# A change to a kernel

A Trainium2 kernel in raw Bass. Each change is traced through the code before it is run; then its result is given, and at the end why.

## The inputs

From the reference program:

~~~python
kernel_name = 'mk_audio_tower_d1_tok_aud1d768_r4_2fd6ad'
~~~

The reference program's inputs, by name, type and shape:

~~~text
x: float32 [64, 4000]
L0_tok_conv_w0: float32 [128, 1, 10]
L0_tok_ln_g0: float32 [128]
L0_tok_ln_b0: float32 [128]
L0_tok_conv_w1: float32 [128, 128, 3]
L0_tok_ln_g1: float32 [128]
L0_tok_ln_b1: float32 [128]
L0_tok_conv_w2: float32 [128, 128, 3]
L0_tok_ln_g2: float32 [128]
L0_tok_ln_b2: float32 [128]
L0_tok_conv_w3: float32 [128, 128, 3]
L0_tok_ln_g3: float32 [128]
L0_tok_ln_b3: float32 [128]
L0_tok_conv_w4: float32 [128, 128, 3]
L0_tok_ln_g4: float32 [128]
L0_tok_ln_b4: float32 [128]
L0_tok_conv_w5: float32 [128, 128, 2]
L0_tok_ln_g5: float32 [128]
L0_tok_ln_b5: float32 [128]
L0_tok_conv_w6: float32 [128, 128, 2]
L0_tok_ln_g6: float32 [128]
L0_tok_ln_b6: float32 [128]
L0_tok_fln_g: float32 [128]
L0_tok_fln_b: float32 [128]
L0_tok_proj_w: float32 [128, 192]
L0_tok_proj_b: float32 [192]
L0_attn_Wq: float32 [192, 192]
L0_attn_bq: float32 [192]
L0_attn_Wk: float32 [192, 192]
L0_attn_bk: float32 [192]
L0_attn_Wv: float32 [192, 192]
L0_attn_bv: float32 [192]
L0_attn_Wo: float32 [192, 192]
L0_attn_bo: float32 [192]
L0_ffn_router_w: float32 [192, 8]
L0_ffn_w_gate: float32 [8, 192, 192]
L0_ffn_w_up: float32 [8, 192, 192]
L0_ffn_w_down: float32 [8, 192, 192]
L0_ffn_ws_gate: float32 [192, 768]
L0_ffn_ws_up: float32 [192, 768]
L0_ffn_ws_down: float32 [768, 192]
L0_ffn_sg_w: float32 [192, 1]
L0_ffn_sg_b: float32 [1]
~~~

## The kernel

This version passes the check below. Parts that the changes do not touch are left out, as marked.

~~~python
from contextlib import ExitStack
from typing import NamedTuple
import concourse.bass as bass
import numpy as np
from concourse import mybir
F32 = mybir.dt.float32
BF16 = mybir.dt.bfloat16
ALU = mybir.AluOpType
ACT = mybir.ActivationFunctionType
AX = mybir.AxisListType
P = 128
CLIPS, SAMPLES, FRAMES = 64, 4000, 12
TAPS0, STRIDE0 = 10, 5
HALF_START = 1920
HALF_SAMPLES = 2005
CHUNK = 20
CHUNK_SAMPLES = STRIDE0 * (CHUNK - 1) + TAPS0
CHUNK_STEP = STRIDE0 * CHUNK
ITERS = 10
RING0, RING1, STEP2 = 40, 20, 10
BATCH_T = 8
TAPS = {1: 3, 2: 3, 3: 3, 4: 3, 5: 2, 6: 2}
TILES = {3: 49, 4: 24, 5: 12, 6: 6}
BLOCK0 = {1: 0, 2: 3, 3: 6, 4: 9, 5: 12, 6: 14}
BLOCKS, EARLY_BLOCKS = 16, 6
EPS = 1e-5
E, HEADS, HD = 192, 12, 16
TOK = CLIPS * FRAMES
TT, NT = 96, 8
FT, NF = 128, 6
HALF = TOK // 2
EXPERTS = 8
HC, ROUTED_HC = 18, 12
SLOTS = [(1, 0, 4, 0), (2, 4, 4, 1), (1, 4, 4, 0), (2, 8, 2, 1),
         (1, 8, 4, 0), (1, 12, 4, 0), (2, 0, 4, 0), (1, 16, 4, 0)]
NS = len(SLOTS)
C1_SLOT = [0, 2, 4, 5, 7]
C2_FIRST, C2_MID, C2_LAST = 6, 1, 3
BANK = [0, 1, 2, 0, 1, 2, 0, 1]
BANK_USED = [2, 2, 5, 3, 3, 3, 3, 3]
BATCH = {0: 1, 2: 2, 3: 3, 5: 4, 6: 5}
FIRST_SLOTS = [s for s in range(NS) if SLOTS[s][3] == 0]
CH_STAGE, CH_TURN, CH_COPY, CH_GRAM, CH_QUAD, CH_SPLIT = (
    {0: 2, 3: 3}, {1: 2, 4: 3}, {2: 2, 5: 3}, {2: 2, 5: 3}, {3: 2, 6: 3}, {4: 2, 7: 3})
SPLIT_STEPS = 5
CONSTS = 5
TOK_CONSTS = 3
ATT_LOADS = 14
QKV_GROUPS = 16
CHUNK_ORDER = list(range(ROUTED_HC, HC)) + list(range(ROUTED_HC))
DOWN_BLOCKS = ROUTED_HC // 3 * 4 + HC - ROUTED_HC
DOWN = [(list(range(ROUTED_HC, HC)), list(range(DOWN_BLOCKS - (HC - ROUTED_HC), DOWN_BLOCKS)), 2 * (HC - ROUTED_HC))]
# ... lines 53 to 55 left out
def ffn_order():
    out, down = [], 0
    for v in range(2 * HC):
        out.append(("hidden", v))
        if down < len(DOWN) and DOWN[down][2] + 1 <= v:
            out.append(("down", down))
            down += 1
    return out + [("down", d) for d in range(down, len(DOWN))]
FFN_ORDER = ffn_order()
def number(i, s):
    if isinstance(i, int) and i == 0:
        return FIRST_SLOTS.index(s)
    return i * NS + (s - (NS - len(FIRST_SLOTS)))
# ... lines 69 to 81 left out
def group(i, s):
    first = isinstance(i, int) and i == 0
    if first and s not in FIRST_SLOTS:
        return None
    layer, t0, tiles, back = SLOTS[s]
    n = number(i, s)
    used = n - BANK_USED[s]
    if first:
        same = [number(0, z) for z in FIRST_SLOTS if z < s and BANK[z] == BANK[s]]
        used = same[-1] if same else None
    par = n % 2 if first else s % 2
    if layer == 1:
        q = t0 // 4
        inputs = [(2 * t - 2) % RING0 for t in range(t0, t0 + 4)]
        if q == 4:
            free = (number(i, C2_FIRST),)
        elif first:
            free = ()
        else:
            free = (number_before(i, C2_FIRST) if q == 0 else number(i, C2_MID if q < 3 else C2_LAST),)
        return Group(n, 1, inputs, RING0, t0, tiles, BANK[s], par, (), used, free, 5 * i + q + 1)
    inputs = [(2 * m - 1) % RING1 for m in range(t0, t0 + tiles)]
    q = (2 * (t0 + tiles - 1) + 1) // 4
    fed = number(i, C1_SLOT[q]) if back == 0 else number_before(i, C1_SLOT[q])
    return Group(n, 2, inputs, RING1, (i - back) * STEP2 + t0, tiles, BANK[s], par, (fed,), used, (), None)
def number_before(i, s):
    if isinstance(i, int):
        return number(i - 1, s)
    return i * NS + (s - (NS - len(FIRST_SLOTS)) - NS)
BEFORE_TAIL = len(FIRST_SLOTS) + NS * (ITERS - 1)
def tail():
# ... lines 113 to 121 left out
    order = []
    while todo:
        best = None
        for k, (layer, t, tiles) in enumerate(todo):
# ... lines 126 to 138 left out
        _, k, need = best
        layer, t, tiles = todo.pop(k)
        n = BEFORE_TAIL + len(order)
        base = STEP2 * (ITERS - 1) if layer == 2 else 0
        if layer == 2:
            inputs = [(2 * m - 1) % RING1 for m in range(t, t + tiles)]
        else:
            inputs = [2 * m + (layer == 3) for m in range(t, t + tiles)]
        order.append(Group(n, layer, inputs, RING1 if layer == 2 else 0, base + t, tiles,
                           (2 + len(order)) % 3, n % 2, (need,), n - 3, (), None))
        for m in range(tiles):
            made[layer, base + t + m] = n
    return order
TAIL = tail()
GROUPS = BEFORE_TAIL + len(TAIL)
def back(i, s, d):
    if isinstance(i, int) and i == 0:
        at = FIRST_SLOTS.index(s) - d
        return group(0, FIRST_SLOTS[at]) if at >= 0 else None
    z = (s - d) % NS
    if z <= s:
        return group(i, z)
    if isinstance(i, int):
        return group(i - 1, z)
    g = group(i, z)
    less = lambda v: None if v is None else v - NS
    return g._replace(n=number_before(i, z), fed=tuple(map(less, g.fed)), bank_free=less(g.bank_free),
                      out_free=tuple(map(less, g.out_free)),
                      out=g.out - STEP2 if g.layer == 2 else g.out)
def audio_tower(nc: bass.Bass, x, conv_w, w0_rows, pick_term, shift, columns, ident, ident_b, proj, proj_b, wq, wk, wv, wo,
                router, gate, up, down, clip_rows, clip_mask, head_rows, rank, out):
    with ExitStack() as ctx:
        def sb(name, shape, dt=F32):
            return ctx.enter_context(nc.sbuf_tensor(name, shape, dt))
        def sem(name):
            return ctx.enter_context(nc.semaphore(name))
# ... lines 175 to 179 left out
        w0 = sb("w0", [P, P])
# ... lines 181 to 185 left out
        w0T = sb("w0T", [P, TAPS0])
        gram = sb("gram", [TAPS0, TAPS0])
        shift_sb = sb("shift_sb", [TAPS0, 2 * CHUNK_STEP])
        gband = sb("gband", [CHUNK_SAMPLES, CHUNK * TAPS0])
        col = sb("col", [P, 16])
        id_f = sb("id_f", [P, P])
        id_b = sb("id_b", [P, P], BF16)
        neg_half, eps = sb("neg_half", [P, CHUNK]), sb("eps", [P, 4])
        stage = sb("stage", [P, 2, CHUNK_SAMPLES])
        stageT = sb("stageT", [CHUNK_SAMPLES, P])
        quad = sb("quad", [P, CHUNK, TAPS0])
        var0 = sb("var0", [P, CHUNK])
        vare0 = sb("vare0", [P, CHUNK])
        rstd0 = sb("rstd0", [P, CHUNK])
# ... lines 200 to 203 left out
        sq = sb("sq", [P, 2, 512])
# ... lines 205 to 237 left out
        heads_out = sb("heads_out", [TT, E])
        logits = sb("logits", [P, NF, EXPERTS + 1])
        prob, key, first, second, gates = (sb(n, [P, NF, EXPERTS]) for n in ("prob", "key", "first", "second", "gates"))
        small = sb("small", [P, 8, NF])
        silu = sq[:, :, 0:HALF]
        ps = ctx.enter_context(nc.psum_tensor("ps", [P, 8, 512], F32))
        prod = [ps[:, b, :] for b in range(3)]
        turn = ps[:, 3, :]
        c0_ps = ps[:, 4:6, :]
        term_ps = ps[:, 6, :].bitcast(BF16)
        chunk_ps = ps[:, 7, :]
        x_in, w0_in, cw_in, cw2_in, col_in = (sem(n) for n in ("x_in", "w0_in", "cw_in", "cw2_in", "col_in"))
        consts = sem("consts")
        w0_step = sem("w0_step")
        w0_turned, gram_made, gband_made, gband_ready = (
            sem(n) for n in ("w0_turned", "gram_made", "gband_made", "gband_ready"))
        cmean_step, cw_ready = sem("cmean_step"), sem("cw_ready")
        staged, stage_turned, stage_copied, gram_x = (
            sem(n) for n in ("staged", "stage_turned", "stage_copied", "gram_x"))
        quad_made, var0_made, vare0_made, rstd0_made, split_step = (
            sem(n) for n in ("quad_made", "var0_made", "vare0_made", "rstd0_made", "split_step"))
        terms_turned, terms_copied, conv0_done, act0_done = (
            sem(n) for n in ("terms_turned", "terms_copied", "conv0_done", "act0_done"))
        conv_done, sq_done, var_done, rstd_step, rstd_done, norm_done, turned, act_done = (
            sem(n) for n in ("conv_done", "sq_done", "var_done", "rstd_step", "rstd_done", "norm_done",
                             "turned", "act_done"))
# ... lines 264 to 282 left out
        def window(c):
            s = stage[:, c, :]
            return bass.AP(tensor=s.tensor, offset=s.offset, ap=[list(s.ap[0]), [STRIDE0, CHUNK], [1, TAPS0]])
        def tiles(buf, first, n):
            return buf[:, bass.ds(first * P, n * P)] if not isinstance(first, int) else buf[:, first * P:(first + n) * P]
        def wait(eng, s, value):
            if not isinstance(value, int) or value > 0:
                eng.wait_ge(s, value)
        def qkv_copy(g, copy):
            b = (4 + g) % 8
            if g < 12:
                dst, t = (qT if g < 6 else kT), g % 2
                return copy(dst[:, (g % 6) // 2, HALF * t:HALF * t + HALF], ps[:, b, 0:HALF])
            return copy(vext[:, 2 * (g - 12):2 * (g - 12) + 2, :, 0:HD],
                        ps[0:TT, b, 0:2 * E].rearrange("p (a h d) -> p a h d", h=HEADS, d=HD))
        moved = nc.dram_tensor("moved", (TOK, E), F32).ap()
# ... lines 299 to 332 left out
        def _(pe):
            def chunk_turn(c, par):
                pe.wait_ge(staged, c + 1)
                wait(pe, quad_made, c)
                nc.tensor.transpose(chunk_ps[0:CHUNK_SAMPLES, 0:P], stage[:, par, :], id_f[:, :]).then_inc(stage_turned, 1)
            def chunk_gram(c):
                pe.wait_ge(stage_copied, c + 1)
                nc.tensor.matmul(chunk_ps[:, P:P + CHUNK * TAPS0], stageT[:, :], gband[:, :],
                                 start=True, stop=True).then_inc(gram_x, 1)
            def batch_turn(b, m, chunks):
                pe.wait_ge(split_step, SPLIT_STEPS * chunks)
                wait(pe, terms_copied, m)
                t0 = BATCH_T * (b % 5)
                for k in range(BATCH_T // 2):
                    last = nc.tensor.transpose(term_ps[:, P * k:P * k + P],
                                               terms[:, t0 + 2 * k:t0 + 2 * k + 2, :].rearrange("p t k -> p (t k)"), id_b[:, :])
                last.then_inc(terms_turned, 1)
            def batch_multiply(m):
                pe.wait_ge(terms_copied, m + 1)
                wait(pe, act0_done, m)
                nc.tensor.matmul(c0_ps[:, 0, :], w0_stack[0:64, :], termsT[0:64, :], start=True, stop=True)
                nc.tensor.matmul(c0_ps[:, 1, :], w0_stack[64:128, :], termsT[64:128, :],
                                 start=True, stop=True).then_inc(conv0_done, 1)
            def multiply(g):
                if g.batch is not None:
                    pe.wait_ge(act0_done, g.batch)
                for n in g.fed:
                    pe.wait_ge(act_done, n + 1)
                if g.bank_free is not None:
                    pe.wait_ge(norm_done, g.bank_free + 1)
                src, taps = acts[g.layer - 1], TAPS[g.layer]
                for t, first in enumerate(g.inputs):
                    for k in range(taps):
                        at = (first + k) % g.wrap if g.wrap else first + k
                        last = nc.tensor.matmul(prod[g.bank][:, P * t:P * t + P], src[:, P * at:P * at + P],
                                                cw[:, BLOCK0[g.layer] + k, :], start=(k == 0), stop=(k == taps - 1))
                last.then_inc(conv_done, 1)
            def turn_group(g):
                pe.wait_ge(norm_done, g.n + 1)
                wait(pe, act_done, g.n)
                for t in range(g.tiles):
                    last = nc.tensor.transpose(turn[:, P * t:P * t + P], yn[:, g.par, P * t:P * t + P], id_f[:, :])
                last.then_inc(turned, 1)
            def step(i, s, last):
                m = 5 * i + BATCH[s] if s in BATCH and not (last and BATCH[s] == 5) else None
                if m is not None:
                    b = BATCH[s]
                    batch_turn(b, m, 2 * i + (1 if b < 2 else 2 if b < 5 else 3))
                g = group(i, s)
                if g is not None:
                    multiply(g)
                    g2 = back(i, s, 2)
                    if g2 is not None:
                        turn_group(g2)
                if m is not None:
                    batch_multiply(m)
                if not last:
                    if s in CH_TURN:
                        chunk_turn(2 * i + CH_TURN[s], CH_TURN[s] % 2)
                    if s in CH_GRAM:
                        chunk_gram(2 * i + CH_GRAM[s])
            pe.wait_ge(w0_in, 5 * 16)
            pe.wait_ge(w0_step, 3)
            nc.tensor.transpose(chunk_ps[:, 0:TAPS0], w0[0:TAPS0, :], id_f[0:TAPS0, 0:TAPS0]).then_inc(w0_turned, 1)
            pe.wait_ge(gram_made, 1)
            nc.tensor.matmul(chunk_ps[0:TAPS0, 32:32 + TAPS0], w0T[:, :], w0T[:, :], start=True, stop=True).then_inc(w0_turned, 1)
            pe.wait_ge(gram_made, 2)
            for t in range(CHUNK):
                at = CHUNK_STEP - STRIDE0 - STRIDE0 * t
                last = nc.tensor.matmul(chunk_ps[0:CHUNK_SAMPLES, P + TAPS0 * t:P + TAPS0 * t + TAPS0],
                                        shift_sb[:, at:at + CHUNK_SAMPLES], gram[:, :], start=True, stop=True)
            last.then_inc(gband_made, 1)
            pe.wait_ge(gband_ready, 1)
            for c in range(2):
                chunk_turn(c, c)
                chunk_gram(c)
            pe.wait_ge(w0_step, W0_SPLIT)
            batch_turn(0, 0, 1)
            batch_multiply(0)
            pe.wait_ge(consts, CONSTS)
            pe.wait_ge(cw_ready, 1)
            for s in range(NS):
                step(0, s, False)
            with pe.Fori(1, ITERS - 1) as i:
                for s in range(NS):
                    step(i, s, False)
            for s in range(NS):
# ... lines 420 to 454 left out
            def turn_tokens(which):
                for t in range(2):
                    pe.wait_ge(ln_norm, NT * which + 4 * (t + 1))
                    for a in range(4 * t, 4 * t + 4):
                        at = TT * (a % 4)
                        nc.tensor.transpose(ps[:, t, at:at + TT], y[:, a, 0:P], id_f[0:TT, 0:TT])
                        last = nc.tensor.transpose(ps[0:E - P, 2 + t, at:at + TT], y[:, a, P:E], id_f[0:TT, 0:TT])
                    last.then_inc(ln_turned, 1)
# ... lines 463 to 487 left out
            for step_a in range(NT + 3):
                a = step_a
                if a < NT:
                    wait(pe, shifted, a)
                    tok = slice(TT * a, TT * a + TT)
                    for c in range(3):
# ... lines 494 to 498 left out
                if 0 <= a < NT:
                    pe.wait_ge(exp_done, a + 1)
                    wait(pe, att_copied, a)
                    for h in range(HEADS):
                        last = nc.tensor.transpose(ps[0:TT, 4 + h // 4, TT * (h % 4):TT * (h % 4) + TT],
# ... lines 504 to 506 left out
                if 0 <= a < NT:
                    pe.wait_ge(heads_done, a + 1)
                    nc.tensor.transpose(ps[:, 7, 256:256 + TT], heads_out[:, 0:P], id_f[0:TT, 0:TT])
                    nc.tensor.transpose(ps[0:E - P, 7, 256 + TT:256 + 2 * TT], heads_out[:, P:E],
                                        id_f[0:TT, 0:TT]).then_inc(heads_turned, 1)
                a = step_a - 2
                if 0 <= a < NT:
                    pe.wait_ge(att_copied, a + 1)
                    wait(pe, heads_copied, 2 * a)
                    for h in range(HEADS):
                        head = 4 * (h % 3) + h // 3
# ... lines 518 to 538 left out
            def hidden_units(v):
                c, t = CHUNK_ORDER[v // 2], v % 2
                wait(pe, hid_ready, v - 1)
                tok = slice(HALF * t, HALF * t + HALF)
                for k, w in enumerate((wg_sb, wu_sb)):
                    o = ps[:, 2 * (v % 2) + k, 0:HALF]
                    nc.tensor.matmul(o, w[0][:, P * c:P * c + P], yT_a[:, tok], start=True, stop=False)
                    last = nc.tensor.matmul(o, w[1][:, P * c:P * c + P], yT_b[:, tok], start=False, stop=True)
                last.then_inc(hid_done, 1)
            def down_products(d):
                chunks, blocks, need = DOWN[d]
                pe.wait_ge(hid_ready, need)
                for f in range(NF):
                    if f % 2 == 0:
# ... lines 553 to 565 left out
        def _(act):
            def square(g):
                act.wait_ge(conv_done, g.n + 1)
                wait(act, var_done, g.n - 1)
                nc.scalar.activation(sq[:, g.par, 0:g.tiles * P], prod[g.bank][:, 0:g.tiles * P], ACT.Square,
                                     scale=P ** -0.5).then_inc(sq_done, 1)
            def gelu(g):
                act.wait_ge(turned, g.n + 1)
                for n in g.out_free:
                    act.wait_ge(conv_done, n + 1)
                nc.scalar.activation(tiles(acts[g.layer], g.out, g.tiles), turn[:, 0:g.tiles * P], ACT.Gelu,
                                     bias=col[:, 8 + g.layer:9 + g.layer], scale=col[:, g.layer:g.layer + 1]).then_inc(act_done, 1)
            def gelu0(b, m, free):
                act.wait_ge(conv0_done, m + 1)
                if free is not None:
                    act.wait_ge(conv_done, free + 1)
                t0 = BATCH_T * (b % 5)
                ring = early[:, t0 * P:(t0 + BATCH_T) * P].rearrange("p (k two l) -> p two k l", two=2, l=P)
                nc.scalar.activation(ring, c0_ps[:, :, :].rearrange("p two (k l) -> p two k l", l=P), ACT.Gelu,
                                     bias=col[:, 8:9], scale=col[:, 0:1]).then_inc(act0_done, 1)
            def step(i, s, last):
                g = group(i, s)
                if g is not None and (g1 := back(i, s, 1)) is not None:
                    square(g1)
                z = s - 1
                if z in BATCH and not (last and BATCH[z] == 5):
                    b = BATCH[z]
                    if b == 5:
                        free = number(i, C1_SLOT[1])
                    elif b == 4:
                        free = number(i, C1_SLOT[0])
                    else:
                        free = None if isinstance(i, int) and i == 0 else number_before(i, C1_SLOT[b + 1])
                    gelu0(b, 5 * i + b, free)
                if g is not None and (g3 := back(i, s, 3)) is not None:
                    gelu(g3)
# ... lines 602 to 636 left out
            def copy_tokens(which):
                for t in range(2):
                    act.wait_ge(ln_turned, 2 * which + t + 1)
                    nc.scalar.activation(yT_a[:, HALF * t:HALF * t + HALF], ps[:, t, 0:HALF], ACT.Copy).then_inc(yTa_ready, 1)
# ... lines 641 to 644 left out
            for step_a in range(NT + 3):
# ... lines 646 to 656 left out
                if 0 <= a < NT:
                    act.wait_ge(att_turned, a + 1)
                    wait(act, values_done, a)
                    nc.scalar.activation(attT[:, :, :].rearrange("p (b h) k -> p b (h k)", b=3), ps[0:TT, 4:7, 0:4 * TT],
                                         ACT.Copy).then_inc(att_copied, 1)
# ... lines 662 to 665 left out
            for v in range(2 * HC):
                act.wait_ge(hid_done, v + 1)
                wait(act, hid_ready, v - 1)
                nc.scalar.activation(silu[:, v % 2, :], ps[:, 2 * (v % 2), 0:HALF], ACT.Silu).then_inc(silu_done, 1)
        @block.gpsimd
        def _(pool):
            def stage_chunk(c, par):
                wait(pool, split_step, SPLIT_STEPS * (c - 2) + 1)
                pool.tensor_copy(stage[:, par, :], x_sb[:, bass.ds(c * CHUNK_STEP, CHUNK_SAMPLES)]
                                 if not isinstance(c, int) else x_sb[:, c * CHUNK_STEP:c * CHUNK_STEP + CHUNK_SAMPLES]).then_inc(staged, 1)
            def rstd_chunk(c):
                pool.wait_ge(vare0_made, c + 1)
                wait(pool, split_step, SPLIT_STEPS * (c - 1) + 1)
                pool.tensor_tensor(rstd0[:, :], vare0[:, :], neg_half[:, :], ALU.pow).then_inc(rstd0_made, 1)
            def rstd_group(g):
                pool.wait_ge(var_done, g.n + 1)
                t = g.tiles
                pool.tensor_tensor(vare[:, g.par, 0:t], var[:, g.par, 0:t], eps[:, 0:t], ALU.add).then_inc(rstd_step, 1)
                pool.wait_ge(rstd_step, g.n + 1)
                wait(pool, norm_done, g.n - 1)
                pool.tensor_tensor(rstd[:, g.par, 0:t], vare[:, g.par, 0:t], neg_half[:, 0:t], ALU.pow).then_inc(rstd_done, 1)
            def step(i, s, last):
                if group(i, s) is not None and (g1 := back(i, s, 1)) is not None:
                    rstd_group(g1)
                if not last:
                    if s in CH_STAGE:
                        stage_chunk(2 * i + CH_STAGE[s], CH_STAGE[s] % 2)
                    if s in CH_QUAD:
                        rstd_chunk(2 * i + CH_QUAD[s])
            pool.memset(neg_half[:, :], -0.5).then_inc(consts, 1)
            pool.memset(eps[:, :], EPS).then_inc(consts, 1)
            pool.memset(terms[:, :, :], 0.0).then_inc(consts, 1)
            pool.memset(early[:, (RING0 - 2) * P:RING0 * P], 0.0).then_inc(consts, 1)
            pool.memset(x1[:, (RING1 - 1) * P:RING1 * P], 0.0).then_inc(consts, 1)
            pool.wait_ge(x_in, 32)
            pool.wait_ge(consts, CONSTS)
            stage_chunk(0, 0)
            stage_chunk(1, 1)
            rstd_chunk(0)
            rstd_chunk(1)
            for s in range(NS):
                step(0, s, False)
            with pool.Fori(1, ITERS - 1) as i:
                for s in range(NS):
                    step(i, s, False)
            for s in range(NS):
                step(ITERS - 1, s, True)
            for g in [group(ITERS - 1, NS - 1)] + TAIL:
                rstd_group(g)
            pool.wait_ge(act_done, GROUPS)
            pool.memset(ones[:, :], 1.0).then_inc(tok_consts, 1)
            pool.memset(yT_b[64:65, :], 1.0).then_inc(tok_consts, 1)
            pool.wait_ge(tok_consts, 2)
            pool.memset(vext, 1.0).then_inc(tok_consts, 1)
            def rstd_tokens(k, sem_in, at, rows, n):
                pool.wait_ge(sem_in, at)
                pool.tensor_scalar(vtok[0:rows, 0:n], mv[0:rows, 0:n, 1], 1.0, EPS, ALU.mult, ALU.add).then_inc(tok_var, 1)
                pool.wait_ge(tok_var, k + 1)
                pool.tensor_tensor(rtok[0:rows, 0:n], vtok[0:rows, 0:n], neg_half[0:rows, 0:n], ALU.pow).then_inc(tok_rstd, 1)
            rstd_tokens(0, fln_stats, 2, P, 6)
            rstd_tokens(1, ln_stats, 2, TT, NT)
            rstd_tokens(2, ln_stats, 4, TT, NT)
        @block.vector
        def _(dve):
            def copy_terms(m):
                dve.wait_ge(terms_turned, m + 1)
                wait(dve, conv0_done, m)
                nc.vector.tensor_copy(termsT[:, :], term_ps[:, 0:512]).then_inc(terms_copied, 1)
            def copy_stage(c):
                dve.wait_ge(stage_turned, c + 1)
                wait(dve, gram_x, c)
                nc.vector.tensor_copy(stageT[:, :], chunk_ps[0:CHUNK_SAMPLES, 0:P]).then_inc(stage_copied, 1)
            def quad_chunk(c, par):
                dve.wait_ge(gram_x, c + 1)
                wait(dve, vare0_made, c)
                nc.vector.tensor_tensor(quad[:, :, :], chunk_ps[:, P:P + CHUNK * TAPS0].rearrange("p (t k) -> p t k", k=TAPS0),
                                        window(par), ALU.mult).then_inc(quad_made, 1)
                dve.wait_ge(quad_made, c + 1)
                nc.vector.tensor_reduce(var0[:, :], quad[:, :, :], AX.X, ALU.add).then_inc(var0_made, 1)
                dve.wait_ge(var0_made, c + 1)
                wait(dve, rstd0_made, c)
                nc.vector.tensor_scalar(vare0[:, :], var0[:, :], 0.0, EPS, ALU.max, ALU.add).then_inc(vare0_made, 1)
            def split_chunk(c, par, used):
                dve.wait_ge(rstd0_made, c + 1)
                k = SPLIT_STEPS * c
                wait(dve, split_step, k)
                nc.vector.tensor_tensor(xs[:, :, :], window(par), rstd0[:, :].unsqueeze(2).to_broadcast([P, CHUNK, TAPS0]),
                                        ALU.mult).then_inc(split_step, 1)
                dve.wait_ge(split_step, k + 1)
                if used is not None:
                    dve.wait_ge(terms_turned, used)
                t = terms[:, CHUNK * par:CHUNK * par + CHUNK, :]
                def section(a, n):
                    return t[:, :, TAPS0 * a:TAPS0 * (a + n)].rearrange("p t (s k) -> p t s k", k=TAPS0)
                def again(v, n):
                    return v[:, :, :].unsqueeze(2).to_broadcast([P, CHUNK, n, TAPS0])
                nc.vector.tensor_copy(section(0, 3), again(xs, 3)).then_inc(split_step, 1)
                dve.wait_ge(split_step, k + 2)
                nc.vector.tensor_tensor(xrest[:, :, :], xs[:, :, :], t[:, :, 0:TAPS0], ALU.subtract).then_inc(split_step, 1)
                dve.wait_ge(split_step, k + 3)
                nc.vector.tensor_copy(section(3, 2), again(xrest, 2)).then_inc(split_step, 1)
                dve.wait_ge(split_step, k + 4)
                nc.vector.tensor_tensor(t[:, :, 5 * TAPS0:6 * TAPS0], xrest[:, :, :], t[:, :, 3 * TAPS0:4 * TAPS0],
                                        ALU.subtract).then_inc(split_step, 1)
            def sum_group(g):
                dve.wait_ge(sq_done, g.n + 1)
                wait(dve, rstd_step, g.n - 1)
                nc.vector.tensor_reduce(var[:, g.par, 0:g.tiles], sq[:, g.par, 0:g.tiles * P].rearrange("p (t c) -> p t c", c=P),
                                        AX.X, ALU.add).then_inc(var_done, 1)
            def norm_group(g):
                dve.wait_ge(rstd_done, g.n + 1)
                wait(dve, turned, g.n - 1)
                t = g.tiles
                nc.vector.tensor_tensor(yn[:, g.par, 0:t * P].rearrange("p (t c) -> p t c", c=P),
                                        prod[g.bank][:, 0:t * P].rearrange("p (t c) -> p t c", c=P),
                                        rstd[:, g.par, 0:t].unsqueeze(2).to_broadcast([P, t, P]), ALU.mult).then_inc(norm_done, 1)
            def step(i, s, last):
                if s in BATCH and not (last and BATCH[s] == 5):
                    copy_terms(5 * i + BATCH[s])
                g = group(i, s)
                g1 = back(i, s, 1) if g is not None else None
                if g1 is not None:
                    sum_group(g1)
                if not last:
                    if s in CH_COPY:
                        copy_stage(2 * i + CH_COPY[s])
                    if s in CH_QUAD:
                        quad_chunk(2 * i + CH_QUAD[s], CH_QUAD[s] % 2)
                if g1 is not None:
                    norm_group(g1)
                if not last and s in CH_SPLIT:
                    c = CH_SPLIT[s]
                    split_chunk(2 * i + c, c % 2, 5 * i + (3 if c == 2 else 5))
            dve.wait_ge(w0_in, 5 * 16)
            done = [0]
            def w0_next(ins):
                done[0] += 1
                ins.then_inc(w0_step, 1)
                dve.wait_ge(w0_step, done[0])
            w0_next(nc.vector.tensor_reduce(w0mean[:, :], w0[:, :], AX.X, ALU.add))
            w0_next(nc.vector.tensor_scalar(w0mean[:, :], w0mean[:, :], -1.0 / P, None, ALU.mult))
            w0_next(nc.vector.tensor_scalar(w0[:, :], w0[:, :], w0mean[:, 0:1], None, ALU.add))
            dve.wait_ge(w0_turned, 1)
            nc.vector.tensor_copy(w0T[:, :], chunk_ps[:, 0:TAPS0]).then_inc(gram_made, 1)
            dve.wait_ge(w0_turned, 2)
            nc.vector.tensor_scalar(gram[:, :], chunk_ps[0:TAPS0, 32:32 + TAPS0], 1.0 / P, None, ALU.mult).then_inc(gram_made, 1)
            dve.wait_ge(gband_made, 1)
            nc.vector.tensor_copy(gband[:, :], chunk_ps[0:CHUNK_SAMPLES, P:P + CHUNK * TAPS0]).then_inc(gband_ready, 1)
            w0_next(nc.vector.tensor_copy(w0term[:, 0, :], w0[:, :]))
            w0_next(nc.vector.tensor_tensor(w0rest[:, :], w0[:, :], w0term[:, 0, :], ALU.subtract))
            w0_next(nc.vector.tensor_copy(w0term[:, 1, :], w0rest[:, :]))
            w0_next(nc.vector.tensor_tensor(w0term[:, 2, :], w0rest[:, :], w0term[:, 1, :], ALU.subtract))
            w0_next(nc.vector.tensor_scalar(w0_stack[:, :], w0term[:, 0, :], pick_sb[:, 0:1], None, ALU.mult))
            for k in (1, 2):
                w0_next(nc.vector.scalar_tensor_tensor(w0_stack[:, :], w0term[:, k, :], pick_sb[:, k:k + 1], w0_stack[:, :],
                                                       ALU.mult, ALU.add))
            assert done[0] == W0_SPLIT
            copy_stage(0)
            quad_chunk(0, 0)
            copy_stage(1)
            quad_chunk(1, 1)
            dve.wait_ge(consts, CONSTS)
            split_chunk(0, 0, None)
            split_chunk(1, 1, None)
            copy_terms(0)
            def centre(a, b, base):
                nc.vector.tensor_reduce(cmean[:, a:b], cw[:, a:b, :], AX.X, ALU.add).then_inc(cmean_step, 1)
                dve.wait_ge(cmean_step, base + 1)
                nc.vector.tensor_scalar(cmean[:, a:b], cmean[:, a:b], -1.0 / P, None, ALU.mult).then_inc(cmean_step, 1)
                dve.wait_ge(cmean_step, base + 2)
                for k in range(a, b):
                    last = nc.vector.tensor_scalar(cw[:, k, :], cw[:, k, :], cmean[:, k:k + 1], None, ALU.add)
                last.then_inc(cw_ready, 1)
# ... lines 839 to 843 left out
            centre(EARLY_BLOCKS, BLOCKS, 2)
            with dve.Fori(1, ITERS - 1) as i:
                for s in range(NS):
                    step(i, s, False)
            for s in range(NS):
                step(ITERS - 1, s, True)
            for g in [group(ITERS - 1, NS - 1)] + TAIL:
                sum_group(g)
                norm_group(g)
            for j in range(6):
                if j in (0, 4):
                    dve.wait_ge(fln_turned, 1 + j // 4)
                last = nc.vector.bn_stats(stat[:, j, :], ps[:, j // 4, P * (j % 4):P * (j % 4) + P])
            last.then_inc(fln_stats, 1)
            dve.wait_ge(fln_stats, 1)
# ... lines 859 to 867 left out
            def norm_tokens(which, h, ready):
# ... lines 869 to 878 left out
                for a in range(NT):
                    nc.vector.tensor_scalar(y[:, a, :], h[:, a, :], mv[0:TT, a, 0:1], rtok[0:TT, a:a + 1],
                                            ALU.subtract, ALU.mult).then_inc(ln_norm, 1)
                for t in range(2):
                    dve.wait_ge(ln_turned, 2 * which + t + 1)
# ... lines 884 to 889 left out
            for step_a in range(NT + 2):
                a = step_a
                if a < NT:
                    dve.wait_ge(scores_done, a + 1)
                    s4 = ps[0:TT, 0:4, 0:3 * TT].rearrange("p r (c k) -> p r c k", k=TT)
                    t4 = top[:, :].rearrange("p (r c) -> p r c", c=3)
                    wait(dve, shifted, a)
                    nc.vector.tensor_reduce(t4, s4, AX.X, ALU.max).then_inc(top_done, 1)
                    dve.wait_ge(top_done, a + 1)
                    wait(dve, att_turned, a - 1)
                    nc.vector.tensor_tensor(att[:, a % 2, :, :].rearrange("p (r c) k -> p r c k", c=3), s4,
                                            t4.unsqueeze(3).to_broadcast([TT, 4, 3, TT]), ALU.subtract).then_inc(shifted, 1)
                a = step_a - 2
                if 0 <= a < NT:
                    dve.wait_ge(values_done, a + 1)
                    o = ps[0:TT, 7, 0:HEADS * (HD + 1)].rearrange("p (h d) -> p h d", d=HD + 1)
                    wait(dve, heads_done, a)
                    nc.vector.reciprocal(rsum[:, :], o[:, :, HD]).then_inc(rsum_done, 1)
                    dve.wait_ge(rsum_done, a + 1)
                    wait(dve, heads_turned, a)
                    nc.vector.tensor_tensor(heads_out[:, :].rearrange("p (c r d) -> p r c d", r=4, d=HD),
                                            o[:, :, 0:HD].rearrange("p (r c) d -> p r c d", c=3),
                                            rsum[:, :].rearrange("p (r c) -> p r c", c=3).unsqueeze(3).to_broadcast([TT, 4, 3, HD]),
                                            ALU.mult).then_inc(heads_done, 1)
            for k in range(NT // 2):
                dve.wait_ge(out_done, k + 1)
# ... lines 916 to 919 left out
            def router_next(ins):
                steps[0] += 1
                ins.then_inc(router_step, 1)
                dve.wait_ge(router_step, steps[0])
            def wide(v):
                return v.unsqueeze(2).to_broadcast([P, NF, EXPERTS])
# ... lines 926 to 949 left out
            def gate_units(v):
                c, t = CHUNK_ORDER[v // 2], v % 2
                dve.wait_ge(silu_done, v + 1)
                nc.vector.tensor_tensor(hidden[:, c, HALF * t:HALF * t + HALF], ps[:, 2 * (v % 2) + 1, 0:HALF], silu[:, v % 2, :],
                                        ALU.mult).then_inc(hid_ready, 1)
            def add_down(d):
                for f in range(NF):
                    if f % 2 == 0:
                        dve.wait_ge(down_done, NF // 2 * d + f // 2 + 1)
                    if d == 0:
                        dve.wait_ge(h2_moved, 32)
                        weight = small[:, 1, f:f + 1]
                    else:
                        dve.wait_ge(acc_done, NF * (d - 1) + f + 1)
                        weight = gates[:, f, d - 1:d]
                    nc.vector.scalar_tensor_tensor(acc[:, f, :], ps[:, 4 + f // 2, E * (f % 2):E * (f % 2) + E], weight, acc[:, f, :],
                                                   ALU.mult, ALU.add).then_inc(acc_done, 1)
            for kind, k in FFN_ORDER:
                (gate_units if kind == "hidden" else add_down)(k)
def layout(a):
    f, b16 = np.float32, mybir.dt.np(BF16)
    w0 = a["L0_tok_conv_w0"][:, 0, :].T
# ... lines 972 to 980 left out
    def with_bias(w, bias):
        return np.concatenate([w, bias[None, :]])
    def by_head(w):
        out = np.zeros((w.shape[0], HEADS, 32), f)
        out[:, :, 0:HD] = w.reshape(w.shape[0], HEADS, HD)
        return out.reshape(w.shape[0], HEADS * 32)
    def beside(w, shared):
        w = np.concatenate([w.transpose(1, 0, 2).reshape(E, EXPERTS * E), shared], axis=1)
        return np.concatenate([w, np.zeros((1, w.shape[1]), f)])
# ... lines 990 to 1000 left out
    same = clip[None, :] == np.arange(8)[:, None]
# ... lines 1002 to 1004 left out
    return {
# ... lines 1006 to 1021 left out
        "rank": np.tile(np.arange(EXPERTS, 0, -1, dtype=f), (P, NF)),
    }
def kernel(**inputs):
    import concourse.bacc as bacc
    from concourse.bass_utils import run_bass_kernel_spmd as run
    arrays = {k: np.ascontiguousarray(v) for k, v in layout({k: np.asarray(v) for k, v in inputs.items()}).items()}
    nc = bacc.Bacc("TRN2", target_bir_lowering=False, num_devices=1)
    ins = {k: nc.dram_tensor(f"in_{k}", v.shape, mybir.dt.from_np(v.dtype), kind="ExternalInput").ap()
           for k, v in arrays.items()}
    out = nc.dram_tensor("out", (TOK, E), F32, kind="ExternalOutput").ap()
    audio_tower(nc, **ins, out=out)
    r = run(nc, [{f"in_{k}": v for k, v in arrays.items()}], core_ids=[0])
    return r.results[0]["out"].reshape(CLIPS, FRAMES, E)
~~~

## The check

Each version is built for the chip and then run in the instruction-level simulator with its race detector on. The run must end, and the outputs must be finite and agree with the reference within bounds. A version can fail by a data race, a semaphore race, a deadlock, NaN or inf, wrong values, a read of memory that it has not written, or a refusal by the build. The simulator fills memory that was never written with NaN and refuses most reads of bytes that still belong to an earlier tile.

## Change 1, to the kernel above

~~~diff
--- before.py
+++ after.py
@@ -36,12 +36,11 @@
 NS = len(SLOTS)
 C1_SLOT = [0, 2, 4, 5, 7]
 C2_FIRST, C2_MID, C2_LAST = 6, 1, 3
-BANK = [0, 1, 2, 0, 1, 2, 0, 1]
-BANK_USED = [2, 2, 5, 3, 3, 3, 3, 3]
+BANKS = 4
 BATCH = {0: 1, 2: 2, 3: 3, 5: 4, 6: 5}
 FIRST_SLOTS = [s for s in range(NS) if SLOTS[s][3] == 0]
-CH_STAGE, CH_TURN, CH_COPY, CH_GRAM, CH_QUAD, CH_SPLIT = (
-    {0: 2, 3: 3}, {1: 2, 4: 3}, {2: 2, 5: 3}, {2: 2, 5: 3}, {3: 2, 6: 3}, {4: 2, 7: 3})
+CH_STAGE, CH_GRAM, CH_QUAD, CH_SPLIT = {0: 2, 3: 3}, {1: 2, 4: 3}, {2: 2, 5: 3}, {4: 2, 7: 3}
+CH_RSTD = {2: (2, 0), 3: (2, 1), 5: (3, 0), 6: (3, 1)}
 SPLIT_STEPS = 5
 CONSTS = 5
 TOK_CONSTS = 3
@@ -85,11 +84,11 @@
         return None
     layer, t0, tiles, back = SLOTS[s]
     n = number(i, s)
-    used = n - BANK_USED[s]
+    used = n - BANKS
     if first:
-        same = [number(0, z) for z in FIRST_SLOTS if z < s and BANK[z] == BANK[s]]
-        used = same[-1] if same else None
-    par = n % 2 if first else s % 2
+        used = n - BANKS if n >= BANKS else None
+    at = n if first else s + len(FIRST_SLOTS)
+    par, bank = at % 2, at % BANKS
     if layer == 1:
         q = t0 // 4
         inputs = [(2 * t - 2) % RING0 for t in range(t0, t0 + 4)]
@@ -99,11 +98,11 @@
             free = ()
         else:
             free = (number_before(i, C2_FIRST) if q == 0 else number(i, C2_MID if q < 3 else C2_LAST),)
-        return Group(n, 1, inputs, RING0, t0, tiles, BANK[s], par, (), used, free, 5 * i + q + 1)
+        return Group(n, 1, inputs, RING0, t0, tiles, bank, par, (), used, free, 5 * i + q + 1)
     inputs = [(2 * m - 1) % RING1 for m in range(t0, t0 + tiles)]
     q = (2 * (t0 + tiles - 1) + 1) // 4
     fed = number(i, C1_SLOT[q]) if back == 0 else number_before(i, C1_SLOT[q])
-    return Group(n, 2, inputs, RING1, (i - back) * STEP2 + t0, tiles, BANK[s], par, (fed,), used, (), None)
+    return Group(n, 2, inputs, RING1, (i - back) * STEP2 + t0, tiles, bank, par, (fed,), used, (), None)
 def number_before(i, s):
     if isinstance(i, int):
         return number(i - 1, s)
@@ -145,7 +144,7 @@
         else:
             inputs = [2 * m + (layer == 3) for m in range(t, t + tiles)]
         order.append(Group(n, layer, inputs, RING1 if layer == 2 else 0, base + t, tiles,
-                           (2 + len(order)) % 3, n % 2, (need,), n - 3, (), None))
+                           n % BANKS, n % 2, (need,), n - BANKS, (), None))
         for m in range(tiles):
             made[layer, base + t + m] = n
     return order
@@ -241,11 +240,12 @@
         small = sb("small", [P, 8, NF])
         silu = sq[:, :, 0:HALF]
         ps = ctx.enter_context(nc.psum_tensor("ps", [P, 8, 512], F32))
-        prod = [ps[:, b, :] for b in range(3)]
-        turn = ps[:, 3, :]
-        c0_ps = ps[:, 4:6, :]
-        term_ps = ps[:, 6, :].bitcast(BF16)
-        chunk_ps = ps[:, 7, :]
+        prod = [ps[:, b, :] for b in range(BANKS)]
+        turn = ps[:, 4, :]
+        c0_ps = ps[:, 5:7, :]
+        chunk_ps = ps[:, 7, 0:CHUNK * TAPS0]
+        term_ps = ps[:, 7, :].bitcast(BF16)[:, 512:]
+        setup_ps = ps[:, 7, :]
         x_in, w0_in, cw_in, cw2_in, col_in = (sem(n) for n in ("x_in", "w0_in", "cw_in", "cw2_in", "col_in"))
         consts = sem("consts")
         w0_step = sem("w0_step")
@@ -337,10 +337,11 @@
                 nc.tensor.transpose(chunk_ps[0:CHUNK_SAMPLES, 0:P], stage[:, par, :], id_f[:, :]).then_inc(stage_turned, 1)
             def chunk_gram(c):
                 pe.wait_ge(stage_copied, c + 1)
-                nc.tensor.matmul(chunk_ps[:, P:P + CHUNK * TAPS0], stageT[:, :], gband[:, :],
+                nc.tensor.matmul(chunk_ps[:, :], stageT[:, :], gband[:, :],
                                  start=True, stop=True).then_inc(gram_x, 1)
-            def batch_turn(b, m, chunks):
+            def batch_turn(b, m, chunks, read):
                 pe.wait_ge(split_step, SPLIT_STEPS * chunks)
+                pe.wait_ge(quad_made, read)
                 wait(pe, terms_copied, m)
                 t0 = BATCH_T * (b % 5)
                 for k in range(BATCH_T // 2):
@@ -353,7 +354,7 @@
                 nc.tensor.matmul(c0_ps[:, 0, :], w0_stack[0:64, :], termsT[0:64, :], start=True, stop=True)
                 nc.tensor.matmul(c0_ps[:, 1, :], w0_stack[64:128, :], termsT[64:128, :],
                                  start=True, stop=True).then_inc(conv0_done, 1)
-            def multiply(g):
+            def multiply(g, between=None):
                 if g.batch is not None:
                     pe.wait_ge(act0_done, g.batch)
                 for n in g.fed:
@@ -362,6 +363,8 @@
                     pe.wait_ge(norm_done, g.bank_free + 1)
                 src, taps = acts[g.layer - 1], TAPS[g.layer]
                 for t, first in enumerate(g.inputs):
+                    if between is not None and t == g.tiles // 2:
+                        batch_turn(*between)
                     for k in range(taps):
                         at = (first + k) % g.wrap if g.wrap else first + k
                         last = nc.tensor.matmul(prod[g.bank][:, P * t:P * t + P], src[:, P * at:P * at + P],
@@ -375,31 +378,35 @@
                 last.then_inc(turned, 1)
             def step(i, s, last):
                 m = 5 * i + BATCH[s] if s in BATCH and not (last and BATCH[s] == 5) else None
+                between = None
                 if m is not None:
                     b = BATCH[s]
-                    batch_turn(b, m, 2 * i + (1 if b < 2 else 2 if b < 5 else 3))
+                    read = 2 if last else 2 + sum(z < s for z in CH_GRAM)
+                    between = (b, m, 2 * i + (1 if b < 2 else 2 if b < 5 else 3), 2 * i + read)
                 g = group(i, s)
+                if g is None and m is not None:
+                    batch_turn(*between)
                 if g is not None:
-                    multiply(g)
+                    multiply(g, between)
                     g2 = back(i, s, 2)
                     if g2 is not None:
                         turn_group(g2)
                 if m is not None:
                     batch_multiply(m)
                 if not last:
-                    if s in CH_TURN:
-                        chunk_turn(2 * i + CH_TURN[s], CH_TURN[s] % 2)
+                    if s in CH_STAGE:
+                        chunk_turn(2 * i + CH_STAGE[s], CH_STAGE[s] % 2)
                     if s in CH_GRAM:
                         chunk_gram(2 * i + CH_GRAM[s])
             pe.wait_ge(w0_in, 5 * 16)
             pe.wait_ge(w0_step, 3)
-            nc.tensor.transpose(chunk_ps[:, 0:TAPS0], w0[0:TAPS0, :], id_f[0:TAPS0, 0:TAPS0]).then_inc(w0_turned, 1)
+            nc.tensor.transpose(setup_ps[:, 0:TAPS0], w0[0:TAPS0, :], id_f[0:TAPS0, 0:TAPS0]).then_inc(w0_turned, 1)
             pe.wait_ge(gram_made, 1)
-            nc.tensor.matmul(chunk_ps[0:TAPS0, 32:32 + TAPS0], w0T[:, :], w0T[:, :], start=True, stop=True).then_inc(w0_turned, 1)
+            nc.tensor.matmul(setup_ps[0:TAPS0, 32:32 + TAPS0], w0T[:, :], w0T[:, :], start=True, stop=True).then_inc(w0_turned, 1)
             pe.wait_ge(gram_made, 2)
             for t in range(CHUNK):
                 at = CHUNK_STEP - STRIDE0 - STRIDE0 * t
-                last = nc.tensor.matmul(chunk_ps[0:CHUNK_SAMPLES, P + TAPS0 * t:P + TAPS0 * t + TAPS0],
+                last = nc.tensor.matmul(setup_ps[0:CHUNK_SAMPLES, P + TAPS0 * t:P + TAPS0 * t + TAPS0],
                                         shift_sb[:, at:at + CHUNK_SAMPLES], gram[:, :], start=True, stop=True)
             last.then_inc(gband_made, 1)
             pe.wait_ge(gband_ready, 1)
@@ -407,7 +414,7 @@
                 chunk_turn(c, c)
                 chunk_gram(c)
             pe.wait_ge(w0_step, W0_SPLIT)
-            batch_turn(0, 0, 1)
+            batch_turn(0, 0, 1, 2)
             batch_multiply(0)
             pe.wait_ge(consts, CONSTS)
             pe.wait_ge(cw_ready, 1)
@@ -673,10 +680,11 @@
                 wait(pool, split_step, SPLIT_STEPS * (c - 2) + 1)
                 pool.tensor_copy(stage[:, par, :], x_sb[:, bass.ds(c * CHUNK_STEP, CHUNK_SAMPLES)]
                                  if not isinstance(c, int) else x_sb[:, c * CHUNK_STEP:c * CHUNK_STEP + CHUNK_SAMPLES]).then_inc(staged, 1)
-            def rstd_chunk(c):
+            def rstd_chunk(c, half):
                 pool.wait_ge(vare0_made, c + 1)
                 wait(pool, split_step, SPLIT_STEPS * (c - 1) + 1)
-                pool.tensor_tensor(rstd0[:, :], vare0[:, :], neg_half[:, :], ALU.pow).then_inc(rstd0_made, 1)
+                v = slice(CHUNK // 2 * half, CHUNK // 2 * (half + 1))
+                pool.tensor_tensor(rstd0[:, v], vare0[:, v], neg_half[:, v], ALU.pow).then_inc(rstd0_made, 1)
             def rstd_group(g):
                 pool.wait_ge(var_done, g.n + 1)
                 t = g.tiles
@@ -690,8 +698,8 @@
                 if not last:
                     if s in CH_STAGE:
                         stage_chunk(2 * i + CH_STAGE[s], CH_STAGE[s] % 2)
-                    if s in CH_QUAD:
-                        rstd_chunk(2 * i + CH_QUAD[s])
+                    if s in CH_RSTD:
+                        rstd_chunk(2 * i + CH_RSTD[s][0], CH_RSTD[s][1])
             pool.memset(neg_half[:, :], -0.5).then_inc(consts, 1)
             pool.memset(eps[:, :], EPS).then_inc(consts, 1)
             pool.memset(terms[:, :, :], 0.0).then_inc(consts, 1)
@@ -701,8 +709,9 @@
             pool.wait_ge(consts, CONSTS)
             stage_chunk(0, 0)
             stage_chunk(1, 1)
-            rstd_chunk(0)
-            rstd_chunk(1)
+            for c in range(2):
+                for half in range(2):
+                    rstd_chunk(c, half)
             for s in range(NS):
                 step(0, s, False)
             with pool.Fori(1, ITERS - 1) as i:
@@ -738,15 +747,16 @@
             def quad_chunk(c, par):
                 dve.wait_ge(gram_x, c + 1)
                 wait(dve, vare0_made, c)
-                nc.vector.tensor_tensor(quad[:, :, :], chunk_ps[:, P:P + CHUNK * TAPS0].rearrange("p (t k) -> p t k", k=TAPS0),
+                nc.vector.tensor_tensor(quad[:, :, :], chunk_ps[:, :].rearrange("p (t k) -> p t k", k=TAPS0),
                                         window(par), ALU.mult).then_inc(quad_made, 1)
+            def var_chunk(c):
                 dve.wait_ge(quad_made, c + 1)
                 nc.vector.tensor_reduce(var0[:, :], quad[:, :, :], AX.X, ALU.add).then_inc(var0_made, 1)
                 dve.wait_ge(var0_made, c + 1)
-                wait(dve, rstd0_made, c)
+                wait(dve, rstd0_made, 2 * c)
                 nc.vector.tensor_scalar(vare0[:, :], var0[:, :], 0.0, EPS, ALU.max, ALU.add).then_inc(vare0_made, 1)
             def split_chunk(c, par, used):
-                dve.wait_ge(rstd0_made, c + 1)
+                dve.wait_ge(rstd0_made, 2 * c + 2)
                 k = SPLIT_STEPS * c
                 wait(dve, split_step, k)
                 nc.vector.tensor_tensor(xs[:, :, :], window(par), rstd0[:, :].unsqueeze(2).to_broadcast([P, CHUNK, TAPS0]),
@@ -780,22 +790,23 @@
                                         prod[g.bank][:, 0:t * P].rearrange("p (t c) -> p t c", c=P),
                                         rstd[:, g.par, 0:t].unsqueeze(2).to_broadcast([P, t, P]), ALU.mult).then_inc(norm_done, 1)
             def step(i, s, last):
+                if not last and s in CH_GRAM:
+                    copy_stage(2 * i + CH_GRAM[s])
+                if not last and s in CH_QUAD:
+                    quad_chunk(2 * i + CH_QUAD[s], CH_QUAD[s] % 2)
+                g = group(i, s)
+                if g is not None and (g2 := back(i, s, 2)) is not None:
+                    norm_group(g2)
                 if s in BATCH and not (last and BATCH[s] == 5):
                     copy_terms(5 * i + BATCH[s])
-                g = group(i, s)
-                g1 = back(i, s, 1) if g is not None else None
-                if g1 is not None:
+                if g is not None and (g1 := back(i, s, 1)) is not None:
                     sum_group(g1)
                 if not last:
-                    if s in CH_COPY:
-                        copy_stage(2 * i + CH_COPY[s])
                     if s in CH_QUAD:
-                        quad_chunk(2 * i + CH_QUAD[s], CH_QUAD[s] % 2)
-                if g1 is not None:
-                    norm_group(g1)
-                if not last and s in CH_SPLIT:
-                    c = CH_SPLIT[s]
-                    split_chunk(2 * i + c, c % 2, 5 * i + (3 if c == 2 else 5))
+                        var_chunk(2 * i + CH_QUAD[s])
+                    if s in CH_SPLIT:
+                        c = CH_SPLIT[s]
+                        split_chunk(2 * i + c, c % 2, 5 * i + (3 if c == 2 else 5))
             dve.wait_ge(w0_in, 5 * 16)
             done = [0]
             def w0_next(ins):
@@ -806,11 +817,11 @@
             w0_next(nc.vector.tensor_scalar(w0mean[:, :], w0mean[:, :], -1.0 / P, None, ALU.mult))
             w0_next(nc.vector.tensor_scalar(w0[:, :], w0[:, :], w0mean[:, 0:1], None, ALU.add))
             dve.wait_ge(w0_turned, 1)
-            nc.vector.tensor_copy(w0T[:, :], chunk_ps[:, 0:TAPS0]).then_inc(gram_made, 1)
+            nc.vector.tensor_copy(w0T[:, :], setup_ps[:, 0:TAPS0]).then_inc(gram_made, 1)
             dve.wait_ge(w0_turned, 2)
-            nc.vector.tensor_scalar(gram[:, :], chunk_ps[0:TAPS0, 32:32 + TAPS0], 1.0 / P, None, ALU.mult).then_inc(gram_made, 1)
+            nc.vector.tensor_scalar(gram[:, :], setup_ps[0:TAPS0, 32:32 + TAPS0], 1.0 / P, None, ALU.mult).then_inc(gram_made, 1)
             dve.wait_ge(gband_made, 1)
-            nc.vector.tensor_copy(gband[:, :], chunk_ps[0:CHUNK_SAMPLES, P:P + CHUNK * TAPS0]).then_inc(gband_ready, 1)
+            nc.vector.tensor_copy(gband[:, :], setup_ps[0:CHUNK_SAMPLES, P:P + CHUNK * TAPS0]).then_inc(gband_ready, 1)
             w0_next(nc.vector.tensor_copy(w0term[:, 0, :], w0[:, :]))
             w0_next(nc.vector.tensor_tensor(w0rest[:, :], w0[:, :], w0term[:, 0, :], ALU.subtract))
             w0_next(nc.vector.tensor_copy(w0term[:, 1, :], w0rest[:, :]))
@@ -820,10 +831,10 @@
                 w0_next(nc.vector.scalar_tensor_tensor(w0_stack[:, :], w0term[:, k, :], pick_sb[:, k:k + 1], w0_stack[:, :],
                                                        ALU.mult, ALU.add))
             assert done[0] == W0_SPLIT
-            copy_stage(0)
-            quad_chunk(0, 0)
-            copy_stage(1)
-            quad_chunk(1, 1)
+            for c in range(2):
+                copy_stage(c)
+                quad_chunk(c, c)
+                var_chunk(c)
             dve.wait_ge(consts, CONSTS)
             split_chunk(0, 0, None)
             split_chunk(1, 1, None)
@@ -847,9 +858,15 @@
                     step(i, s, False)
             for s in range(NS):
                 step(ITERS - 1, s, True)
-            for g in [group(ITERS - 1, NS - 1)] + TAIL:
-                sum_group(g)
-                norm_group(g)
+            every = [group(ITERS - 1, NS - 2), group(ITERS - 1, NS - 1)] + TAIL
+            normed = 0
+            for k, g in enumerate(every):
+                after = max(every[k + 1].fed) if 1 <= k + 1 < len(every) and every[k + 1].fed else 0
+                if k > 0:
+                    sum_group(g)
+                while normed <= k and (normed < k or after >= g.n - 2 or g is every[-1]):
+                    norm_group(every[normed])
+                    normed += 1
             for j in range(6):
                 if j in (0, 4):
                     dve.wait_ge(fln_turned, 1 + j // 4)
~~~

### Trace

**Step 1, the hunks in order.**
- Constants: `BANK`/`BANK_USED` become `BANKS = 4`. Chunk tables become `CH_STAGE {0,3}`, `CH_GRAM {1,4}`, `CH_QUAD {2,5}`, `CH_SPLIT {4,7}`, plus `CH_RSTD`.
- `group`, `tail`: bank is number mod 4, `bank_free` is n-4.
- PSUM: prod banks 0-3, turn 4, c0 5-6; chunk, terms and setup share bank 7.
- PE: `batch_turn` gains a `quad_made` wait and moves inside `multiply`; chunk turn and gram change steps; setup uses `setup_ps`.
- Pool: `rstd_chunk` runs in halves, two `rstd0_made` increments per chunk.
- DVE: quad and variance are split; `norm_group` moves to back 2; step order changes; the tail norm is deferred.

**Step 2, bank and parity numbering.** `FIRST_SLOTS` = 0,2,4,5,6,7, length 6. Later `number` is 8i+s-2, congruent to s+6 mod 8, so `at % 4` equals n % 4 and `at % 2` equals n % 2. In trip 0, n=0..5 gives banks 0,1,2,3,0,1; trip 1 slot 0 is n=6, bank 2, `bank_free` 2. `BEFORE_TAIL` is 6+72=78, bank 2, following n=77 in bank 1. `back` lowers `bank_free` by 8 and leaves the bank alone. The numbering is continuous.

**Step 3, product banks.** `multiply(n)` waits `norm_done` for n-4+1. Norm(n-4) follows rstd, sum and square of that group, so both readers of the bank have finished. In trip 0 only n=4 and n=5 reuse banks, with waits 1 and 2. ACT square(n-1) and DVE norm(n-2) touch different banks. Closed by `pe.wait_ge(norm_done, g.bank_free + 1)`.

**Step 4, layout of bank 7.** Chunk data takes 200 fp32, bytes 0-799. Terms take bf16 elements 512-1023, bytes 1024-2047. The bytes are disjoint, but the Trainium skill's PSUM page makes any PE write beside a DVE access of the same bank and quadrant a collision. Four orderings are needed.

**Step 5, can a batch transpose meet a chunk read?** `read` is 2 at s=0, 3 at s=2 and 3, 4 at s=5 and 6, plus 2i. Before s=0 the last gram is chunk 2i+1, requiring count 2i+2. Gram 2i+2 ends s=1, requiring 2i+3. Chunk 2i+3 is turned at the end of s=3, after that step's batch, and its gram ends s=4, requiring 2i+4. All match. At i=9 no chunks are made; the total is 2+18=20 and `read` asks 18+2=20. The setup call asks 2. Closed by `pe.wait_ge(quad_made, read)`.

**Step 6, can a chunk write meet `copy_terms`?** In every batch step `batch_multiply(m)` precedes `chunk_turn` and waits `terms_copied` m+1. Steps 1 and 4 have no batch, and the preceding batch was already multiplied. Chunk turn against the previous quad is held by `wait(pe, quad_made, c)`; gram overwriting the turned samples in columns 0-127 is held by `stage_copied`. Setup is serialised by `gram_made` and `gband_ready`.

**Step 7, written bits.** Gram uses `start=True`, clearing the bits of bank 7 but not its data. In the tower nothing in that bank accumulates over several matmuls. The inserted `batch_turn` sits between complete k groups at `t == g.tiles // 2`, and lands in another bank than the product. With tiles 2 or 4 the insertion point is 1 or 2, so it always occurs once. For an absent group (i=0, s=3) `batch_turn` is called directly. The bf16 transposes have aligned unit-step pairs.

**Step 8, rstd halves.** Chunk c ends at `rstd0_made` 2c+2. Split waits 2c+2; vare0 is overwritten after 2c. Pool produces chunk 2i+2 at steps 2 and 3, before split at 4; chunk 2i+3 at 5 and 6, before split at 7. Var_chunk(2i+3) at step 5 needs 4i+6, reached at pool step 3. Both halves wait for split(c-1)'s first operation, protecting rstd0. In setup var_chunk(1) needs 2, supplied by chunk 0's halves; split(0) then releases chunk 1's halves. Closes.

**Step 9, quad, var0 and stage.** `quad_chunk(c)` waits `vare0_made` c, so the old reduce and scalar operations are complete before quad or var0 is rewritten. Var_chunk waits `quad_made` c+1. Stage slot reuse waits for split(c-2)'s first operation, which follows turn and quad of c-2.

**Step 10, does the delayed norm cycle?** At step n, PE multiplies n, then turns n-2. DVE norms n-2, copies terms and sums n-1. Terms come mid-multiply, before the PE waits for either. Sum(n-1) needs square(n-1), from the preceding PE step; norm(n-2) needs rstd from the preceding pool step. Gelu(n-3) needs the previous PE turn, and turn(n-2) then waits for it. At s=4 DVE `copy_stage` needs the turn ending PE s=3, then norm releases PE turning. At s=5 quad comes first and releases `batch_turn`. No cycle in trips 0, middle or 9.

**Step 11, two-deep buffers.** DVE order is still sum(n-1), norm(n-1), sum(n). Thus before pool writes `vare` for n, pow(n-2) has finished. `rstd` is protected by `norm_done` n-1, `var` by `rstd_step`, `yn` by `turned`. Trip 0 norms 0,1,2,3 at steps 4,5,6,7, then 4 at trip 1 step 0: none is skipped.

**Step 12, the tail.** After trip 9, slot 5 (n=75) is normed and slot 6 (n=76) summed. `every` begins at 76 with no second sum. At k=1 sum(77) precedes norm(76); norm(75) already completed, so `vare[1]` is free. Each k norms through k-1, so sum(k+1) always follows norm(k-1). If the next group feeds on the current one, `after >= g.n - 2` norms it immediately; the final group empties the rest. Could PE turn a group earlier than DVE norms it? The PE tail order is left out, so a match cannot be confirmed.

**Step 13, leaving the tower.** The first token products on PE are left out too; pool's visible handover waits `act_done` for GROUPS, which implies the last norm and turn reads are over. Moved turn and c0 banks show no visible conflict. `term_ps` and `chunk_ps` slices stay in range, and added operands use PE, DVE or pool legally; pool touches only SBUF.

**Step 14, weighing.** The printed lines order every changed access in the tower. The riskiest is the shared bank 7, closed by `quad_made >= read` in one direction and `terms_copied >= m+1` in the other. A deadlock from the unseen PE tail order is the remaining risk. The forecast is a pass.

Verdict before the run: it passes the check (chance of passing: 80 in 100).

### Result

The version passed the check.

## Why change 1 passed

A near version failed with a data race:

~~~text
RaceCondition: Single-core race (core 0)
WRITE(sq) without proper synchronization with prior op READ(sq) which is DVE instruction #45, but this WRITE is only synchronized with DVE instructions through #44.
Prior Instruction I-3186 : DVE TensorReduce wait:S[sq_done]>=1 out=[dt.float32@var_set:[[8, 128], [1, 4]]] in=[dt.float32@sq_set:[[1024, 128], [128, 4], [1, 128]]] op=AluOpType.add axis=AxisListType.X  update:S[var_done]++1
Current Instruction I-2150 : ACT Activation wait:S[conv_done]>=2 out=[dt.float32@sq_set:[[1024, 128], [1, 512]]] in=[dt.float32@ps_set:[[4096, 128], [1, 512]], 0, 0.08838834764831845, 0] func=ActivationFunctionType.Square  update:S[sq_done]++1
~~~

From that version to this one:

~~~diff
--- before.py
+++ after.py
@@ -88,5 +88,6 @@
     if first:
         used = n - BANKS if n >= BANKS else None
-    par, bank = (s + len(FIRST_SLOTS)) % 2, (s + len(FIRST_SLOTS)) % BANKS
+    at = n if first else s + len(FIRST_SLOTS)
+    par, bank = at % 2, at % BANKS
     if layer == 1:
         q = t0 // 4
~~~

The easiest place to break is trip 0, where slots 1 and 3 are absent. The order numbers n=0..5 then belong to slots 0,2,4,5,6,7. `square` guards `sq[:, g.par, ...]` only with `wait(act, var_done, g.n - 1)`, which proves that group n-2 was reduced. That rule of the code is enough only if consecutive groups take opposite halves.

`at = n if first else s + len(FIRST_SLOTS)` with `par, bank = at % 2, at % BANKS` gives parities 0,1,0,1,0,1. Trip 1 slot 0 (n=6) continues with 0.

The near version used `(s + len(FIRST_SLOTS)) % 2` in trip 0 as well, giving 0,0,0,1,0,1. Its message fits exactly. The ACT Square with `conv_done>=2` is n=1 and carries no `var_done` wait. The DVE reduce with `sq_done>=1` is n=0 and still reads half 0.

By the same formula its trip 0 banks would be 2,0,2,3,0,1. Group 2 would reuse bank 2 with `bank_free` None, and group 4 would reuse group 1's bank while its `bank_free` names group 0. The present line gives 0,1,2,3,0,1, so `used = n - BANKS` names the bank's true last user.

On a chip. No chip run of this version is shown, and a pass in the simulator leaves that open.

The trace in hindsight. The forecast was right. Step 2 decided it: it ties parity and bank to n across trip 0, later trips and the tail, which is what the near version lacked. Step 11 applies the two-deep rule to `vare`, `rstd`, `var` and `yn`, but leaves out `sq`, the buffer in the near version's message. `wait(act, var_done, g.n - 1)` closes it. Steps 12 and 13 rested partly on left-out lines: the PE tail order, the contents of TAIL and the first token products. The pass settles, in the simulator, the tail-order deadlock doubt that steps 12 and 14 left open, and shows no conflict from the moved banks.

To carry over. When slot choice is tied to a position in a schedule whose first trip skips positions, list that trip's parities and banks by issue number, and check that each "n-2" or "n-BANKS" wait names the slot's real last user, for every buffer indexed by it.
